# A change to a kernel

A Trainium2 kernel in raw Bass. Each change is traced through the code before it is run; then its result is given, and at the end why.

## The inputs

From the reference program:

~~~python
kernel_name = 'mk_conv_attn_hybrid_d4_conv_nchw512_r4_bdd4ac'
~~~

The reference program's inputs, by name, type and shape:

~~~text
x: float32 [2, 128, 16, 16]
L0_conv_wq: float32 [16, 128]
L0_conv_bq: float32 [16]
L0_conv_wk: float32 [16, 128]
L0_conv_bk: float32 [16]
L0_conv_wv: float32 [128, 128]
L0_conv_bv: float32 [128]
L0_conv_gamma_pos: float32 [1]
L0_conv_gamma_chan: float32 [1]
L0_conv_alpha: float32 [1]
L0_conv_beta: float32 [1]
L1_conv_weight: float32 [128, 128, 3, 3]
L1_conv_bias: float32 [128]
L1_conv_mask_weight: float32 [128]
L1_conv_filter: float32 [128, 1]
L2_attn_W_Q: float32 [128, 128]
L2_attn_b_Q: float32 [128]
L2_attn_W_K: float32 [128, 128]
L2_attn_b_K: float32 [128]
L2_attn_W_V: float32 [128, 128]
L2_attn_b_V: float32 [128]
L2_attn_W_O: float32 [128, 128]
L2_attn_b_O: float32 [128]
L2_ffn_Wr: float32 [8, 128]
L2_ffn_br: float32 [8]
L2_ffn_W1: float32 [8, 128, 256]
L2_ffn_b1: float32 [8, 256]
L2_ffn_W2: float32 [8, 256, 128]
L2_ffn_b2: float32 [8, 128]
L3_attn_l_in_w: float32 [384, 128]
L3_attn_l_in_b: float32 [384]
L3_attn_l_out_w: float32 [128, 128]
L3_attn_l_out_b: float32 [128]
L3_attn_g_in_w: float32 [384, 128]
L3_attn_g_in_b: float32 [384]
L3_attn_g_out_w: float32 [128, 128]
L3_attn_g_out_b: float32 [128]
L3_attn_ffn_w1: float32 [512, 128]
L3_attn_ffn_b1: float32 [512]
L3_attn_ffn_w2: float32 [128, 512]
L3_attn_ffn_b2: float32 [128]
L3_attn_ln1_g: float32 [128]
L3_attn_ln1_b: float32 [128]
L3_attn_ln2_g: float32 [128]
L3_attn_ln2_b: float32 [128]
L3_ffn_gate_w: float32 [128, 16]
L3_ffn_routing_bias: float32 [16]
L3_ffn_w1: float32 [16, 128, 1365]
L3_ffn_w2: float32 [16, 128, 1365]
L3_ffn_w3: float32 [16, 1365, 128]
L3_ffn_sw1: float32 [128, 1365]
L3_ffn_sw2: float32 [128, 1365]
L3_ffn_sw3: float32 [1365, 128]
~~~

## The kernel

This version passes the check below. Parts that the changes do not touch are left out, as marked.

~~~python
from contextlib import ExitStack
import concourse.bass as bass
from concourse import mybir
F32 = mybir.dt.float32
BF16 = mybir.dt.bfloat16
F32R = mybir.dt.float32r
ALU = mybir.AluOpType
ACT = mybir.ActivationFunctionType
AX = mybir.AxisListType
C = 128
B = 2
SIDE = 16
PIX = SIDE * SIDE
N = B * PIX
NT = N // 128
C8 = C // 8
GROUP = 4
HEADS, HD = 8, 16
# ... lines 19 to 31 left out
WINDOW = 5
# ... lines 33 to 41 left out
L3_COLS = [("g_in", 3 * C), ("l_in", 3 * C), ("g_out", 2 * C), ("l_out", 2 * C), ("ffn1", FF), ("ffn2", FT * C),
           ("g_bq", 2), ("l_bq", 2), ("g_bk", 1), ("l_bk", 1), ("ffn_b1", FT), ("gate", E3)]
ROWS = [("bv", C), ("bV", C), ("bO", C), ("br", E2), ("g_bv", C), ("l_bv", C), ("g_out_b", C), ("l_out_b", C), ("ffn_b2", C), ("ln1_g", C), ("ln1_b", C),
# ... lines 45 to 55 left out
LN_ATT2, LN_FFN2, LN_ATT3, LN_MID3, LN_END3, LN_FFN3 = range(6)
# ... lines 57 to 60 left out
WARM_NORM = {LN_ATT2: 10, LN_FFN2: 18, LN_ATT3: 12, LN_MID3: 16, LN_FFN3: 30}
WARM_COPY = 1
def turn_of(k):
    return k - (k > LN_END3)
WINDOWS = [(0, 0, 128 - WINDOW), (128 - 2 * WINDOW, 128 - WINDOW, 128 + WINDOW), (128, 128 + WINDOW, PIX)]
EDGE_Q, EDGE_K = 2 * WINDOW, 4 * WINDOW
EDGE = EDGE_Q * HEADS
ROWS4 = 4
UNITS = []
for _b in range(B):
    UNITS += [("g", _b, 0), ("g", _b, 1), ("e", _b, 1), ("l", _b, 0), ("l", _b, 2)]
# ... lines 72 to 88 stand in the diff
def build(nc, x_in, conv_w, taps_w, att_w, experts2_w, b2_w, l3_w, rows_w, sw1_in, sw2_in, sw3_in, w1_in, w2_in, w3_in, out):
    with ExitStack() as ctx:
        sems = {}
        def sem(name):
            if name not in sems:
                sems[name] = ctx.enter_context(nc.semaphore(name))
            return sems[name]
        def sb(name, shape, dt=F32):
            return ctx.enter_context(nc.sbuf_tensor(name, shape, dt))
        ROOM = 13312
# ... lines 99 to 113 left out
        bank = [ctx.enter_context(nc.psum_tensor(f"bank{i}", [128, 512], F32)) for i in range(8)]
# ... lines 115 to 126 left out
        def c3(name):
            a, n = L3_AT[name]
            return l3[:, a:a + n]
        def row(name, mid=None):
            a, n = ROW_AT[name]
            r = rows[:, a:a + n]
            return r if mid is None else r.unsqueeze(1).broadcast_to([128, mid, n])
        ident = sb("ident", [128, 128])
        ident_bf = sb("ident_bf", [128, 128], BF16)
        band = sb("band", [128, 128], BF16)
        edge_band = sb("edge_band", [128, EDGE_K], BF16)
# ... lines 138 to 140 left out
        head_mask = sb("head_mask", [128, HEADS])
        pair_mask = sb("pair_mask", [128, 2])
        den_row = sb("den_row", [128, 4])
        ramp = sb("ramp", [128, SIDE])
        before = sb("before", [128, E3, E3])
# ... lines 146 to 187 left out
        u3 = sb("u3", [128, NT, C])
# ... lines 189 to 197 left out
        nothing = sb("nothing", [1, 1])
# ... lines 199 to 230 left out
        q3 = [[room("keys", [128, N]) for half in range(2)] for s in "gl"]
# ... lines 232 to 237 left out
        p3T = room("keys", [128, TURN_SLOTS, 512])
        o3 = sb("o3", [128, 2, 512])
        rd3 = sb("rd3", [128, 16])
        rd3_wide = sb("rd3_wide", [128, 4, 4, 32])
        ob3 = sb("ob3", [128, B, 2, 2, PIX])
# ... lines 243 to 254 left out
        count = sb("count", [128, E3])
# ... lines 256 to 274 left out
        spread = sb("spread", [128, 2, N], F32R)
# ... lines 276 to 281 left out
        def _(sp):
# ... lines 283 to 305 left out
            def load_chunk(p, k, always=False):
# ... lines 307 to 317 left out
                with sp.If(other < 1):
                    sp.sem_inc(sem(f"w1_in{p}"), 16)
                    sp.sem_inc(sem(f"w2_in{p}"), 16)
                    sp.sem_inc(sem(f"w3_in{p}"), 32)
# ... lines 322 to 333 left out
        def _(pool):
# ... lines 335 to 397 left out
        def _(pe):
# ... lines 399 to 404 left out
            pe.sem_inc(sem("expert2_mm"), CREDIT)
            pe.sem_inc(sem("down_mm"), 1)
            pe.sem_inc(sem("scatter_mm"), 1)
            pe.sem_inc(sem("spread_mm"), 1)
# ... lines 409 to 480 left out
            def ln_transpose(k, b, spare):
                keep_warm(spare, WARM_NORM[k])
                for t in range(NT):
                    pe.wait_ge(sem("y_ready"), NT * turn_of(k) + t + 1)
                    tr(bank[b + t // 2][:, 128 * (t % 2):128 * (t % 2) + 128], y[k][:, t, :], ident[:]).then_inc(sem("yT_mm"), 1)
# ... lines 486 to 504 left out
            for t in range(NT):
                pe.wait_ge(sem("kqb_ready"), t // 2 + 1)
                last = mm(bank[1][:, 128 * t:128 * t + 128], kqb[:, t // 2, :], ident[:], start=False,
# ... lines 508 to 510 left out
            for b in range(B):
                pe.wait_ge(sem("ek_ready"), b + 1)
                for t in range(2):
                    last = tr(bank[3][:, (2 * b + t) * 128:(2 * b + t) * 128 + 128], ek[:, b, 128 * t:128 * t + 128],
                              ident[:])
# ... lines 516 to 525 left out
            for t in range(NT):
                last = tr(bank[3][:, 128 * t:128 * t + 128], eq[:, t, :], ident[:])
# ... lines 528 to 530 left out
            for t in range(NT):
                last = mm(bank[4][:, HEADS * t:HEADS * t + HEADS], eqT[:, 128 * t:128 * t + 128], ksum[:, t // 2, :],
# ... lines 533 to 539 left out
            for t in range(NT):
                last = mm(bank[7][:, 128 * t:128 * t + 128],
                          rden2[:, t, :, :].rearrange("p h c -> p (h c)"), ident[:],
# ... lines 543 to 559 left out
            def hidden2(i, p):
# ... lines 561 to 563 left out
                for half in range(2):
                    mm(bank[4 + 2 * (p % 2) + half][:, :], ew2[p][:, C * half:C * half + C], yt[:],
                       start=True, stop=True).then_inc(sem("hidden2_mm"), 1)
            def output2(i, p):
                e = STEPS2 * i + p
                pe.wait_ge(sem("y2_added"), e + 1)
                for half in range(2):
                    pe.wait_ge(sem("h2_ready"), 2 * CREDIT + 2 * e + half + 1)
                    for t in range(NT):
                        last = mm(bank[2 + p % 2][:, 128 * t:128 * t + 128],
                                  h2[:, 2 * (p % 2) + half, 128 * t:128 * t + 128],
                                  ew2[p][:, 2 * C + C * half:3 * C + C * half],
                                  start=(half == 0 and t == 0), stop=(half == 1 and t == NT - 1),
# ... lines 577 to 585 left out
            for t in range(NT):
                last = tr(bank[0][0:E2, 128 * t:128 * t + 128], comb2[:, t, :], ident[:])
# ... lines 588 to 594 left out
            ln_transpose(LN_ATT3, 2, spare=0)
            pe.wait_ge(sem("l3_in"), 16)
            yt = yT[LN_ATT3]
            def queries_keys(s):
                w = c3(("g_in", "l_in")[s])
                images_product(bank[5 + 2 * s], w[:, C:2 * C], LN_ATT3).then_inc(sem("k3_mm"), 1)
                mm(bank[4 + 2 * s][:, :], w[:, 0:C], yt[:], start=True, stop=True).then_inc(sem("q3_mm"), 1)
            def global_values():
                pe.wait_ge(sem("k3_ready"), 1)
                for t in range(NT):
                    last = mm(bank[5][:, 128 * t:128 * t + 128], yt[:, 128 * t:128 * t + 128], c3("g_in")[:, 2 * C:3 * C],
# ... lines 606 to 612 stand in the diff
                        last = mm(bank[6 + b][:, 128 * w:128 * w + 128], yt[:, b * PIX + start:b * PIX + start + 128],
                                  c3("l_in")[:, 2 * C:3 * C], start=True, stop=True)
                last.then_inc(sem("vl_mm"), 1)
            def scores(u):
                kind, b, t = UNITS[u]
                if u:
                    pe.wait_ge(sem("exp3"), PART_AT[u])
                if kind == "e":
                    start = b * PIX + WINDOWS[t][0]
                    pe.wait_ge(sem("q_edge_ready"), 1)
                    mm(bank[0][0:EDGE, 0:EDGE_K], q_edge[:, b, :, :].rearrange("p q h -> p (q h)"),
                       k3[1][:, start:start + EDGE_K], start=True, stop=False)
                    mm(bank[0][0:EDGE, 0:EDGE_K], ident_bf[:, 0:EDGE], edge_band[:], start=False, stop=True)\
                        .then_inc(sem("score3_mm"), 1)
                    return
                s = "gl".index(kind)
                n = PIX if kind == "g" else 128
                queries = b * PIX + (128 * t if kind == "g" else WINDOWS[t][0])
                keys = b * PIX + (0 if kind == "g" else WINDOWS[t][0])
                if kind == "l":
                    for r in range(ROWS4):
                        mm(bank[r][:, 0:2 * n], ident_bf[:], band[:].unsqueeze(1).broadcast_to([128, 2, n]),
# ... lines 635 to 656 stand in the diff
                    return
                for i in range(4):
                    r, part = (g, i) if kind == "g" else (2 * g + i // 2, i % 2)
                    last = tr(to[:, 128 * i:128 * i + 128], p3[:, u % 2, r, 128 * part:128 * part + 128], ident[:])
                last.then_inc(sem("p3T_mm"), 1)
# ... lines 662 to 675 stand in the diff
                                  vl[0:EDGE_K, b * len(WINDOWS) + t, h, :], turned[:, :, h],
                                  start=True, stop=True, tile_position=(0, r))
                elif kind == "g":
# ... lines 679 to 721 stand in the diff
                if s == 1:
                    last.then_inc(sem("att3_mm"), 1)
            queries_keys(0)
            queries_keys(1)
            pe.wait_ge(sem("masks_made"), 1)
            pe.wait_ge(sem("k3_ready"), 1)
            scores(0)
            global_values()
# ... lines 730 to 754 stand in the diff
            keep_warm(2, 1)
            spread_quotients(3)
            keep_warm(2, WARM_DIVIDE)
            project(1, 1)
            ln_transpose(LN_MID3, 5, spare=0)
            for f in range(FT):
                images_product(bank[1 + f], c3("ffn1")[:, 128 * f:128 * f + 128], LN_MID3).then_inc(sem("ff3_mm"), 1)
            for b in range(B):
                for f in range(FT):
                    pe.wait_ge(sem("hf3_ready"), f + 1)
                    for t in range(2):
                        token = b * PIX + 128 * t
                        last = mm(bank[0 if b else 6][:, 128 * t:128 * t + 128], hf3[:, f, token:token + 128],
                                  c3("ffn2")[:, C * f:C * f + C], start=(f == 0 and t == 0),
# ... lines 769 to 772 left out
            for t in range(NT):
                wait_turned(LN_FFN3, t // 2)
                last = mm(bank[4][:, E3 * t:E3 * t + E3], yt[:, 128 * t:128 * t + 128], c3("gate"), start=True, stop=True)
# ... lines 776 to 793 left out
            def places():
                pe.wait_ge(sem("chosen_ready"), 1)
                flat = chosen_bf[:].rearrange("p t e -> p (t e)")
                mm(bank[6][:, 0:NT * E3], earlier_bf[:], flat, start=True, stop=False, skip_group_check=True)
# ... lines 798 to 805 left out
            def gather(p, k, first=False):
# ... lines 807 to 810 left out
                for t in range(NT):
                    for part in range(3):
                        mm(bank[4][:, 0:SLOTS], y_bf[:, t, part, :], pick_bf[:, p, t, :],
                           start=(t == 0 and part == 0), stop=(t == NT - 1 and part == 2))
# ... lines 815 to 824 left out
            def scatter(p):
                mm(bank[7][:, :], ye_hi[:, p, :], spread[:, p, :], start=False, stop=False, skip_group_check=True)
                return mm(bank[7][:, :], ye_lo[:, p, :], spread[:, p, :], start=False, stop=False, skip_group_check=True)
            for t in range(HT):
                shared_up(t)
                if t == 1:
                    for q in range(NT):
                        mm(bank[7][:, 128 * q:128 * q + 128], t5[:, q, :], ident[:], start=(q == 0), stop=False,
# ... lines 833 to 840 left out
            def compute(p, k, uses):
# ... lines 842 to 844 left out
                for g, (t0, t1) in enumerate(GROUPS):
                    slot = (3 * (1 - p) + g) % 2
                    pe.wait_ge(sem("he_ready"), 3 * k + g + 1)
                    for w, b, name in ((w1, slot, "a3_mm"), (w2, 2 + slot, "b3_mm")):
# ... lines 849 to 858 left out
                for t in range(HT):
                    for g, (t0, _) in enumerate(GROUPS):
# ... lines 861 to 878 left out
        def _(act):
            act.sem_inc(sem("h2_ready"), 2 * CREDIT)
            act.sem_inc(sem("spread_ready"), 1)
            def copy(dst, src):
                return nc.scalar.activation(dst, src, ACT.Copy)
# ... lines 884 to 887 left out
            copy(x0T[:].rearrange("p t c -> p (t c)"), bank[3][:, :]).then_inc(sem("x0T_ready"), 1)
            for b in range(B):
                act.wait_ge(sem("nmax0_ready"), b + 1)
                for t in range(2):
                    nc.scalar.activation(p0[:, b, t, :], bank[4 + b][:, PIX * t:PIX * t + PIX], ACT.Exp,
# ... lines 893 to 895 left out
            for b in range(B):
                nc.scalar.activation(pc[:, b, :], bank[6][:, C * b:C * b + C], ACT.Exp, bias=minc[:, b:b + 1], scale=-1.0,
                                     accum_out=sumc[:, b:b + 1]).then_inc(sem("expc"), 1)
            for b in range(B):
                act.wait_ge(sem("p0T_mm"), b + 1)
                copy(p0T[:, b, :, :].rearrange("p t n -> p (t n)"), bank[b][:, :]).then_inc(sem("p0T_ready"), 1)
# ... lines 902 to 905 left out
            def prepare(func):
                nc.scalar.activation(nothing[:], ones[0:1, 0:1], func).then_inc(sem("act_prepared"), 1)
                prepared[0] += 1
                act.wait_ge(sem("act_prepared"), prepared[0])
            prepared = [0]
            def deviation(k):
                prepare(ACT.Sqrt)
                act.wait_ge(sem("lmv_ready"), k + 1)
                nc.scalar.activation(lsd[:, k, :], lmv[:, k, :, 1], ACT.Sqrt, bias=eps[:]).then_inc(sem("lsd_ready"), 1)
            def ln_copy(k, b):
                for half in range(2):
                    act.wait_ge(sem("yT_mm"), NT * turn_of(k) + 2 * half + 2)
                    copy(yT[k][:, PIX * half:PIX * half + PIX], bank[b + half][:, 0:PIX])\
# ... lines 919 to 921 left out
            for b in range(B):
                last = copy(t2[:, 2 * b:2 * b + 2, :].rearrange("p t c -> p (t c)"), bank[7 if b else 3][:, 0:PIX])
            last.then_inc(sem("t2_ready"), 1)
            prepare(ACT.Exp)
            for b in range(B):
                act.wait_ge(sem("knmax_ready"), 1)
                nc.scalar.activation(ek[:, b, :], bank[0][:, PIX * b:PIX * b + PIX], ACT.Exp, bias=knmax[:, b:b + 1],
                                     accum_out=sek[:, b:b + 1]).then_inc(sem("ek_ready"), 1)
            act.wait_ge(sem("ekT_mm"), 1)
            copy(ekT[:].rearrange("p t c -> p (t c)"), bank[3][:, :]).then_inc(sem("ekT_ready"), 1)
            act.wait_ge(sem("qs_ready"), 1)
            nc.scalar.activation(eq[:].rearrange("p t c -> p (t c)"), qs[:].rearrange("p g c -> p (g c)"), ACT.Exp)\
                .then_inc(sem("eq_ready"), 1)
            act.wait_ge(sem("eqT_mm"), 1)
            copy(eqT[:], bank[3][:, :]).then_inc(sem("eqT_ready"), 1)
            act.wait_ge(sem("num2_mm"), 1)
            copy(num2[:], bank[6][:, :]).then_inc(sem("num2_ready"), 1)
# ... lines 939 to 941 left out
            nc.scalar.activation(e2[:], lg2[:], ACT.Exp).then_inc(sem("e2_ready"), 1)
            prepare(ACT.Gelu)
            with act.Fori(0, E2 // STEPS2) as i:
                for p in range(STEPS2):
                    e = STEPS2 * i + p
                    act.wait_ge(sem(f"ew2_in{p}"), 16 * i + 16)
                    act.wait_ge(sem("expert2_mm"), e + 1)
                    for half in range(2):
                        h = 2 * (p % 2) + half
                        act.wait_ge(sem("hidden2_mm"), 2 * e + half + 1)
                        nc.scalar.activation(h2[:, h, :], bank[4 + h][:, :], ACT.Gelu,
                                             bias=ew2[p][:, 4 * C + half:4 * C + half + 1]).then_inc(sem("h2_ready"), 1)
# ... lines 954 to 974 stand in the diff
                                         bias=nmax3[0:EDGE, u, 0:1]).then_inc(sem("exp3"), 1)
                    return
                m = PIX if kind == "g" else 128
                for r in range(ROWS4):
                    act.wait_ge(sem("nmax3_ready"), PART_AT[u] + r + 1)
                    for half in range(2):
                        last = nc.scalar.activation(p3[:, u % 2, r, m * half:m * half + m],
                                                    bank[r][:, m * half:m * half + m], ACT.Exp,
# ... lines 983 to 1004 stand in the diff
            for f in range(FT):
                act.wait_ge(sem("ff3_mm"), f + 1)
                nc.scalar.activation(hf3[:, f, :], bank[1 + f][:, :], ACT.Relu, bias=c3("ffn_b1")[:, f:f + 1])\
                    .then_inc(sem("hf3_ready"), 1)
            deviation(LN_END3)
            deviation(LN_FFN3)
            ln_copy(LN_FFN3, 5)
            act.wait_ge(sem("lg3_ready"), 1)
            nc.scalar.activation(e3[:], lg3[:], ACT.Exp).then_inc(sem("e3_ready"), 1)
# ... lines 1014 to 1018 left out
            def copy_turned_choice(p, k):
                act.wait_ge(sem("scatter_mm"), k + 1)
                act.wait_ge(sem("spread_mm"), k + 2)
                copy(spread[:, p, :], bank[6][:, :]).then_inc(sem("spread_ready"), 1)
            def activate(p, k):
                for g, (t0, t1) in enumerate(GROUPS):
                    slot = (3 * (1 - p) + g) % 2
# ... lines 1026 to 1028 left out
                    nc.scalar.activation(silu[:, slot, 0:n], bank[slot][:, 0:n], ACT.Silu)\
# ... lines 1030 to 1045 left out
        def _(dve):
            tt = nc.vector.tensor_tensor
            ts = nc.vector.tensor_scalar
            stt = nc.vector.scalar_tensor_tensor
            done = [0]
            def note(ins):
                done[0] += 1
                ins.then_inc(sem("dve_step"), 1)
            def settle(ins=None):
                if ins is not None:
                    note(ins)
                dve.wait_ge(sem("dve_step"), done[0])
            def flat(x):
                return x.rearrange("p a b -> p (a b)")
            dve.sem_inc(sem("y2_added"), CREDIT)
            dve.sem_inc(sem("he_ready"), CREDIT)
            dve.sem_inc(sem("ye_ready"), 1)
            dve.wait_ge(sem("conv_in"), 16)
            dve.wait_ge(sem("rows_in"), 16)
            note(tt(mix[:, 0:1], cc("alpha"), cc("gamma_pos"), ALU.mult))
            note(tt(mix[:, 1:2], cc("beta"), cc("gamma_chan"), ALU.mult))
            note(stt(mix[:, 2:3], cc("alpha"), 1.0, cc("beta"), ALU.add, ALU.add))
            settle(stt(mask_w[:], cc("filter"), 1.0, cc("mask_weight"), ALU.is_equal, ALU.mult))
            note(ts(mask_w[:], mask_w[:], -2.0 / (SIDE - 1), None, ALU.mult))
            dve.wait_ge(sem("k0_mm"), 1)
            ts(k0[:], bank[1][0:C8, :], cc("bk")[0:C8, :], None, ALU.add).then_inc(sem("k0_ready"), 1)
            dve.wait_ge(sem("v0_mm"), 1)
            tt(v0T[:], bank[2][:, :].rearrange("p (t c) -> p t c", t=NT), row("bv", NT), ALU.add)\
# ... lines 1074 to 1081 left out
            for b in range(B):
                dve.wait_ge(sem("exp0"), 2 * b + 2)
                settle(nc.vector.reciprocal(sum0[:, b, :], sum0[:, b, :]))
                settle(ts(sum0[:, b, :], sum0[:, b, :], mix[:, 0:1], None, ALU.mult))
                for t in range(2):
                    ts(p0[:, b, t, :], p0[:, b, t, :], sum0[:, b, t:t + 1], None, ALU.mult).then_inc(sem("p0_ready"), 2)
            dve.wait_ge(sem("expc"), B)
            settle(nc.vector.reciprocal(sumc[:], sumc[:]))
            settle(ts(sumc[:], sumc[:], mix[:, 1:2], None, ALU.mult))
            for b in range(B):
                ts(pc[:, b, :], pc[:, b, :], sumc[:, b:b + 1], None, ALU.mult).then_inc(sem("pc_ready"), 1)
            dve.wait_ge(sem("pcT_mm"), 1)
            nc.vector.tensor_copy(flat(pcT[:]), bank[2][:, 0:B * C]).then_inc(sem("pcT_ready"), 1)
            for b in range(B):
# ... lines 1096 to 1098 left out
                note(nc.vector.bn_aggr(gmv[:, b, :], gst[:, b, :]))
            settle()
            dve.sem_inc(sem("gmv_ready"), 1)
            dve.wait_ge(sem("group_made"), 1)
            for b in range(B):
                grid = x1[:, b, :].rearrange("p (h w) -> p h w", h=SIDE)
                note(nc.vector.tensor_reduce(sums[:, 0, b, :], grid, AX.X, ALU.add))
                note(nc.vector.tensor_reduce(sums[:, 1, b, :], grid.rearrange("p h w -> p w h"), AX.X, ALU.add))
            dve.wait_ge(sem("gmean_mm"), 1)
            note(tt(gdev[:], gmv[:, :, 0], bank[0][:, 0:B], ALU.subtract))
# ... lines 1109 to 1111 left out
            note(nc.vector.tensor_reduce(total[:], sums[:, 0, :, :], AX.X, ALU.add))
# ... lines 1113 to 1115 left out
            ts(gvar[:], bank[1][:, 0:B], EPS, None, ALU.add).then_inc(sem("gvar_ready"), 1)
# ... lines 1117 to 1146 left out
            for b in range(B):
# ... lines 1148 to 1150 left out
                ts(pad[:, b, 1:1 + SIDE, 1:1 + SIDE], mask[:, b, :, :], 0.0, None, ALU.max).then_inc(sem("pad_ready"), 1)
# ... lines 1152 to 1157 left out
            def measure(k, src, tiles, gain=None):
# ... lines 1159 to 1163 left out
                if tiles[-1] == NT - 1:
                    last.then_inc(sem("lmv_ready"), 1)
                    dve.wait_ge(sem("lmv_ready"), k + 1)
                    note(ts(lve[:, k, :], lmv[:, k, :, 1], EPS, None, ALU.add))
                else:
                    settle(last)
                if gain is not None:
                    for t in tiles:
                        note(stt(z3[:, t, :], src(t), lmv[:, k, t, 0:1], gain, ALU.subtract, ALU.mult))
            def normalise(k, src, gain=None, shift=None, out=None, measured=0):
# ... lines 1174 to 1177 left out
                for t in range(NT):
                    if gain is None:
                        ins = ts(y[k][:, t, :], src(t), lmv[:, k, t, 0:1], lr[:, k, t:t + 1], ALU.subtract, ALU.mult)
# ... lines 1181 to 1185 left out
                    else:
                        note(ins)
# ... lines 1188 to 1200 left out
            ts(knmax[:], kmax[:], -1.0, None, ALU.mult).then_inc(sem("knmax_ready"), 1)
            settle(ts(kq[:], kmax[:], ca("bK"), ca("bQ"), ALU.add, ALU.add))
            dve.wait_ge(sem("ident_made"), 1)
            for b in range(B):
                ts(kqb[:, b, :], ones[:], kq[:, b:b + 1], None, ALU.mult).then_inc(sem("kqb_ready"), 1)
            dve.wait_ge(sem("v2_mm"), 1)
            tt(v2[:], bank[2][:, :].rearrange("p (t c) -> p t c", t=NT), row("bV", NT), ALU.add).then_inc(sem("v2_ready"), 1)
            dve.wait_ge(sem("q2_mm"), 1)
            settle(nc.vector.tensor_reduce(qmax[:], bank[1][:, :].rearrange("p (g c) -> p g c", c=HD), AX.X, ALU.max))
            tt(qs[:], bank[1][:, :].rearrange("p (g c) -> p g c", c=HD),
               qmax[:].unsqueeze(2).broadcast_to([128, NT * HEADS, HD]), ALU.subtract).then_inc(sem("qs_ready"), 1)
            dve.wait_ge(sem("masks_made"), 1)
            nc.vector.tensor_reduce(pair_mask[:], head_mask[:].rearrange("p (r l) -> p l r", l=2), AX.X, ALU.add)\
                .then_inc(sem("pairs_made"), 1)
            dve.wait_ge(sem("ek_ready"), B)
            for b in range(B):
                last = ts(ksum[:, b, :], head_mask[:], sek[:, b:b + 1], None, ALU.mult)
# ... lines 1218 to 1222 left out
            note(tt(t2[:], t2[:], row("bO", NT), ALU.add))
            dve.wait_ge(sem("den2_mm"), 1)
            settle(nc.vector.reciprocal(rd2[:], bank[4][:, 0:NT * HEADS]))
            nc.vector.tensor_copy(rden2[:].rearrange("p t h c -> p (t h) c"),
                                  rd2[:].unsqueeze(2).broadcast_to([128, NT * HEADS, HD])).then_inc(sem("rden2_ready"), 1)
            dve.wait_ge(sem("spread2_mm"), 1)
            dve.wait_ge(sem("num2_ready"), 1)
            for b in range(B):
                part = slice(PIX * b, PIX * b + PIX)
                tt(heads2[:, part], bank[7][:, part], num2[:, part], ALU.mult).then_inc(sem("heads2_ready"), 1)
            dve.wait_ge(sem("att2_mm"), 1)
            settle(tt(flat(t3[:]), bank[0][:, :], flat(t2[:]), ALU.add))
            normalise(LN_FFN2, tiles_of(t3))
            def logits(lg, b, n, bias, m):
                settle(tt(lg[:], bank[b][:, 0:NT * n].rearrange("p (t e) -> p t e", e=n), row(bias, NT), ALU.add))
# ... lines 1238 to 1241 left out
            def compare(x, cmp, n):
                other = x[:].unsqueeze(2).broadcast_to([128, NT, n, n])
                own = x[:].unsqueeze(3).broadcast_to([128, NT, n, n])
                note(tt(tiles(cmp[:, 0, :, :], n), other, own, ALU.is_gt))
                settle(tt(tiles(cmp[:, 1, :, :], n), other, own, ALU.is_equal))
# ... lines 1247 to 1256 left out
            settle(nc.vector.reciprocal(s2[:], s2[:]))
# ... lines 1258 to 1264 left out
            with dve.Fori(0, E2 // STEPS2) as i:
                for p in range(STEPS2):
                    e = STEPS2 * i + p
                    dve.wait_ge(sem("expert2_mm"), CREDIT + e + 1)
                    dve.wait_ge(sem("t4_added"), e + 1)
                    for t in range(NT):
                        last = stt(t4[:, t, :], bank[2 + p % 2][:, 128 * t:128 * t + 128],
                                   comb2[:, t, bass.ds(e, 1)], t4[:, t, :], ALU.mult, ALU.add)
                    last.then_inc(sem("t4_added"), 1)
                    dve.wait_ge(sem("t4_added"), e + 2)
                    dve.sem_inc(sem("y2_added"), 1)
            dve.wait_ge(sem("bias2_mm"), 1)
# ... lines 1277 to 1290 stand in the diff
                return tt(dst, src.rearrange("p (t h c) -> p t h c", t=n, h=HEADS),
                          bias.unsqueeze(1).broadcast_to([128, n, HEADS, HD]), ALU.add)
            def global_values():
# ... lines 1294 to 1300 stand in the diff
                        at = b * PIX + edge
                        last = tt(q_edge[:, b, :, :].rearrange("p q (r l) -> p q r l", l=2)[:, :, :, half],
                                  q3[1][half][:, at:at + EDGE_Q].unsqueeze(2).broadcast_to([128, EDGE_Q, HEADS // 2]),
                                  head_mask[:].rearrange("p (r l) -> p r l", l=2)[:, :, half].unsqueeze(1)
                                  .broadcast_to([128, EDGE_Q, HEADS // 2]), ALU.mult)
                last.then_inc(sem("q_edge_ready"), 1)
            def local_values():
                nw = len(WINDOWS)
                dve.wait_ge(sem("vl_mm"), 1)
# ... lines 1310 to 1312 left out
            def largest(u):
                kind = UNITS[u][0]
                dve.wait_ge(sem("score3_mm"), u + 1)
                if kind == "e":
                    nc.vector.tensor_reduce(nmax3[0:EDGE, u, 0:1], bank[0][0:EDGE, 0:EDGE_K], AX.X, ALU.max,
                                            negate=True).then_inc(sem("nmax3_ready"), 1)
                    return
                m = PIX if kind == "g" else 128
                for r in range(ROWS4):
                    nc.vector.tensor_reduce(nmax3[:, u, 2 * r:2 * r + 2],
# ... lines 1323 to 1368 stand in the diff
            add_attention(1)
            normalise(LN_MID3, tiles_of(u3), gain=row("ln1_g"), shift=lambda t: row("ln1_b"), measured=NT // B)
            dve.wait_ge(sem("y_ready"), NT * turn_of(LN_MID3) + NT)
            settle(tt(u3[:], y[LN_MID3][:], row("ffn_b2", NT), ALU.add))
            note(tt(t4[:], t4[:], row("ln2_b", NT), ALU.add))
            for b in range(B):
                own = u3[:, 2 * b:2 * b + 2, :]
                dve.wait_ge(sem("ffn3_mm"), b + 1)
                settle(tt(flat(own), bank[0 if b else 6][:, 0:PIX], flat(own), ALU.add))
                if b == 0:
                    measure(LN_END3, tiles_of(u3), range(NT // B), gain=row("ln2_g"))
            normalise(LN_END3, tiles_of(u3), gain=row("ln2_g"), shift=lambda t: t4[:, t, :], out=t5, measured=NT // B)
# ... lines 1381 to 1390 left out
            def weigh():
# ... lines 1392 to 1394 left out
                settle(nc.vector.reciprocal(s3[:], s3[:]))
# ... lines 1396 to 1399 left out
                note(tt(weight_bf[:, :, :, 2], left[:], weight_bf[:, :, :, 1], ALU.subtract))
            def find_places():
# ... lines 1402 to 1404 left out
                note(ts(place[:], place[:], -1.0, None, ALU.add))
                settle(nc.vector.tensor_copy(count[:], bank[6][:, E3 * NT:E3 * NT + E3]))
                settle(ts(chunks[:], count[:], 0.0, None, ALU.is_gt))
                for n in range(1, BLOCKS):
                    settle(stt(chunks[:], count[:], float(n * SLOTS), chunks[:], ALU.is_gt, ALU.add))
                settle(tt(cmp3[:, 0, 0:E3, :], before[:], chunks[:].unsqueeze(1).broadcast_to([128, E3, E3]), ALU.mult))
                settle(nc.vector.tensor_reduce(first[:], cmp3[:, 0, 0:E3, :], AX.X, ALU.add))
            def order_chunks():
                settle(tt(pairs[:, 0:1], first[:, E3 - 1:E3], chunks[:, E3 - 1:E3], ALU.add))
                settle(ts(pairs[:, 1:2], pairs[:, 0:1], 0.5, -0.25, ALU.mult, ALU.add))
                settle(ts(pairs[:, 2:3], pairs[:, 1:2], ROUND, ROUND, ALU.add, ALU.subtract))
                settle(stt(pairs[:, 3:4], pairs[:, 2:3], -2.0, pairs[:, 0:1], ALU.mult, ALU.add))
                note(nc.vector.tensor_copy(pairs_int[:], pairs[0:1, 2:4]))
                by_pair = plan[:, 4, :].rearrange("p (i l) -> p i l", l=2)
                settle(stt(by_pair, chunk_odd[:], pairs[:, 2:3], chunk_half[:], ALU.mult, ALU.add))
                settle(ts(pairs[:, 4:5], pairs[:, 2:3], 2.0, None, ALU.mult))
                settle(ts(plan[:, 0, :], chunk_no[:], pairs[:, 4:5], None, ALU.is_ge))
# ... lines 1422 to 1424 left out
            def plan_experts():
# ... lines 1426 to 1428 left out
                note(ts(plan[:, 0, :], plan[:, 0, :], -1.0, None, ALU.add))
            def plan_blocks():
                settle(tt(reach[:], reach[:], first[:].unsqueeze(1).broadcast_to([128, NK, E3]), ALU.mult))
                settle(nc.vector.tensor_reduce(plan[:, 3, :], reach[:], AX.X, ALU.max))
                note(tt(plan[:, 2, 2:NK], plan[:, 0, 2:NK], plan[:, 0, 0:NK - 2], ALU.not_equal))
                settle(tt(plan[:, 1, :], plan[:, 4, :], plan[:, 3, :], ALU.subtract))
                settle(ts(plan[:, 1, :], plan[:, 1, :], float(BLOCKS), float(SLOTS), ALU.min, ALU.mult))
                settle(nc.vector.tensor_copy(plan_int[:], plan[0:1, 0:3, :]))
                dve.sem_inc(sem("plan_ready"), 1)
            def choose(p, k):
                e = dve.value_load(plan_int[0:1, 0, bass.ds(k, 1)], min_val=0, max_val=E3 - 1)
                at = dve.value_load(plan_int[0:1, 1, bass.ds(k, 1)], min_val=0, max_val=BLOCKS * SLOTS)
                for t in range(NT):
                    last = ts(pick_bf[:, p, t, :], slot_no[:, bass.ds(at, SLOTS)], place[:, t, bass.ds(e, 1)], None,
# ... lines 1443 to 1450 left out
            def multiply(p, k):
                dve.wait_ge(sem("down_mm"), k + 1)
                for g, (t0, t1) in enumerate(GROUPS):
                    slot = (3 * (1 - p) + g) % 2
# ... lines 1455 to 1457 left out
                    tt(he[:, p, t0:t1, :].rearrange("p t s -> p (t s)"), bank[2 + slot][:, 0:n], silu[:, slot, 0:n],
# ... lines 1459 to 1466 left out
            for part in (spread, ye_hi, ye_lo):
                note(ts(part[:, 0, :], slot_no[:, 0:part.shape[2]], 0.0, None, ALU.mult))
            note(nc.vector.memset(plan[:, 2, 0:2], 0.0))
# ... lines 1470 to 1474 left out
            settle(ts(chosen[:], rank3[:], float(K3), None, ALU.is_lt))
# ... lines 1476 to 1499 left out
            nc.vector.tensor_copy(flat(outT[:]), bank[7][:, :]).then_inc(sem("out_ready"), 1)
# ... lines 1501 to 1505 left out
        for name, (first, count) in at.items():
# ... lines 1507 to 1532 left out
        for half in range(2):
# ... lines 1534 to 1571 left out
~~~

## The check

Each version is built for the chip and then run in the instruction-level simulator with its race detector on. The run must end, and the outputs must be finite and agree with the reference within bounds. A version can fail by a data race, a semaphore race, a deadlock, NaN or inf, wrong values, a read of memory that it has not written, or a refusal by the build. The simulator fills memory that was never written with NaN and refuses most reads of bytes that still belong to an earlier tile.

## Change 1, to the kernel above

~~~diff
--- before.py
+++ after.py
@@ -72,17 +72,36 @@
 UNITS_B = len(UNITS) // B
 PARTS = {"g": 4, "e": 1, "l": 4}
 TURNS = {"g": 4, "e": 1, "l": 2}
-BY_ACT = {"g": (3,), "e": (), "l": (1,)}
 ATTENDS = {"g": 2, "e": 1, "l": 2}
+AHEAD = {"g": 3, "e": 1, "l": 1}
 def total_before(table):
     out = [0]
     for kind, _, _ in UNITS:
         out.append(out[-1] + table[kind])
     return out
-PART_AT, TURN_AT, ATTEND_AT = total_before(PARTS), total_before(TURNS), total_before(ATTENDS)
-TURN_LIST = [(u, g) for u, (kind, _, _) in enumerate(UNITS) for g in range(TURNS[kind])]
-TURN_BY_ACT = [g in BY_ACT[UNITS[u][0]] for u, g in TURN_LIST]
-TURN_COUNT = [TURN_BY_ACT[:n + 1].count(TURN_BY_ACT[n]) for n in range(len(TURN_LIST))]
+PART_AT, ATTEND_AT = total_before(PARTS), total_before(ATTENDS)
+DENOMINATORS_AFTER = {UNITS_B - 1: 0, UNITS_B: 1, 2 * UNITS_B - 2: 2}
+SPREAD_AFTER = {UNITS_B: 0, UNITS_B + 1: 1}
+PROJECT_AFTER = UNITS_B + 2
+COPY_OUT_AFTER = {UNITS_B - 2: 0, UNITS_B: 1, 2 * UNITS_B - 2: 2}
+TURNED = []
+for _u, (_kind, _, _) in enumerate(UNITS):
+    TURNED += [("turn", _u, _g) for _g in range(AHEAD[_kind])]
+    if _u == len(UNITS) - 1:
+        TURNED.append(("spread", 2))
+    TURNED += [("turn", _u, _g) for _g in range(AHEAD[_kind], TURNS[_kind])]
+    if _u in SPREAD_AFTER:
+        TURNED.append(("spread", SPREAD_AFTER[_u]))
+    if _u in DENOMINATORS_AFTER:
+        TURNED.append(("denominators", DENOMINATORS_AFTER[_u]))
+    if _u == PROJECT_AFTER:
+        TURNED.append(("project", 0))
+BY_ACT = [_n for _n, _e in enumerate(TURNED) if _e[0] == "turn" and UNITS[_e[1]][0] == "g" and _e[2] == 2]
+TURN_AT = {_e: _n for _n, _e in enumerate(TURNED)}
+def taken(n):
+    return sum((m in BY_ACT) == (n in BY_ACT) for m in range(n + 1))
+TURN_ORDER = [_e for _e in TURNED if _e[0] == "turn"]
+TURN_SLOT = {_e: _n for _n, _e in enumerate(TURN_ORDER)}
 TURN_SLOTS = 4
 def attend_of(u, g):
     return ATTEND_AT[u] + (g // 2 if UNITS[u][0] == "g" else g) + 1
@@ -606,7 +625,7 @@
                               start=True, stop=True)
                 last.then_inc(sem("vg_mm"), 1)
             def local_values():
-                pe.wait_ge(sem("q3_ready"), 4)
+                pe.wait_ge(sem("q3_ready"), 3)
                 pe.wait_ge(sem("k3_ready"), 2)
                 for b in range(B):
                     for w, (start, _, _) in enumerate(WINDOWS):
@@ -635,22 +654,24 @@
                            start=True, stop=False, skip_group_check=True)
                 for half in range(2):
                     if u == 0:
-                        pe.wait_ge(sem("q3_ready"), half + 1)
+                        pe.wait_ge(sem("q3_odd" if half else "q3_ready"), 1)
                     for r in range(ROWS4):
                         rows4 = slice(32 * r, 32 * r + 32)
                         last = mm(bank[r][:, n * half:n * half + n], q3[s][half][rows4, queries:queries + 128],
                                   k3[s][rows4, keys:keys + n], start=(kind == "g"), stop=True,
                                   tile_position=(32 * r, 0), skip_group_check=True)
                 last.then_inc(sem("score3_mm"), 1)
-            def wait_copied(n):
-                pe.wait_ge(sem("p3T_act" if TURN_BY_ACT[n] else "p3T_dve"), TURN_COUNT[n])
+            def wait_taken(n):
+                pe.wait_ge(sem("taken_act" if n in BY_ACT else "taken_dve"), taken(n))
+            def room_to_turn(*what):
+                n = TURN_AT[what]
+                if n >= 2:
+                    wait_taken(n - 2)
+                return bank[6 + n % 2]
             def turn(u, g):
                 kind = UNITS[u][0]
-                n = TURN_AT[u] + g
+                to = room_to_turn("turn", u, g)
                 pe.wait_ge(sem("exp3"), PART_AT[u] + (g + 1 if kind != "l" else 2 * g + 2))
-                if n >= 2:
-                    wait_copied(n - 2)
-                to = bank[6 + n % 2]
                 if kind == "e":
                     tr(to[0:EDGE_K, 0:EDGE], p3[0:EDGE, u % 2, 0, 0:EDGE_K], ident[0:EDGE, 0:EDGE])\
                         .then_inc(sem("p3T_mm"), 1)
@@ -662,14 +683,14 @@
             def attend(u, a):
                 kind, b, t = UNITS[u]
                 for g in ((2 * a, 2 * a + 1) if kind == "g" else (a,)):
-                    wait_copied(TURN_AT[u] + g)
+                    wait_taken(TURN_AT["turn", u, g])
                 if b and kind == "g" and t == 0 and a == 0:
-                    pe.wait_ge(sem("ob3_ready"), 1)
+                    pe.wait_ge(sem("o3_copied"), 1)
                 if b and kind == "e":
-                    pe.wait_ge(sem("u3_added"), 1)
+                    pe.wait_ge(sem("o3_copied"), 2)
                 if kind == "e":
                     _, first, end = WINDOWS[t]
-                    turned = p3T[0:EDGE_K, TURN_AT[u] % TURN_SLOTS, 0:EDGE].rearrange("p (q h) -> p q h", h=HEADS)
+                    turned = p3T[0:EDGE_K, TURN_SLOT["turn", u, 0] % TURN_SLOTS, 0:EDGE].rearrange("p (q h) -> p q h", h=HEADS)
                     for h in range(HEADS):
                         r = 32 * (h % 4)
                         last = mm(bank[5][r:r + 32, h // 4 * PIX + first:h // 4 * PIX + end],
@@ -679,43 +700,40 @@
                     for j in range(2):
                         for i in range(4):
                             r, h = 32 * i, 4 * a + i
-                            slot = (TURN_AT[u] + h // 2) % TURN_SLOTS
+                            slot = TURN_SLOT["turn", u, h // 2] % TURN_SLOTS
                             n = 2 * (h % 2) + j
                             last = mm(bank[4][r:r + 32, a * PIX + 128 * t:a * PIX + 128 * t + 128],
                                       vg[:, 2 * b + j, h, :], p3T[:, slot, 128 * n:128 * n + 128],
                                       start=(j == 0), stop=(j == 1), tile_position=(0, r))
                 else:
                     start, first, end = WINDOWS[t]
-                    slot = (TURN_AT[u] + a) % TURN_SLOTS
+                    slot = TURN_SLOT["turn", u, a] % TURN_SLOTS
                     for i in range(4):
                         r, h = 32 * i, 4 * a + i
                         last = mm(bank[5][r:r + 32, a * PIX + first:a * PIX + end], vl[:, b * len(WINDOWS) + t, h, :],
                                   p3T[:, slot, 128 * i + first - start:128 * i + end - start],
                                   start=True, stop=True, tile_position=(0, r))
                 last.then_inc(sem("attend3"), 1)
-            def den_bank(n):
-                return bank[0] if n == 3 else bank[4 + n % 2]
             def denominators(n):
                 pe.wait_ge(sem("o3_copied"), n + 1)
-                if n:
-                    pe.wait_ge(sem("ob3_ready"), n)
+                to = bank[0] if n == 3 else room_to_turn("denominators", n)
                 for q in range(4):
-                    last = mm(den_bank(n)[:, 4 * q:4 * q + 4], o3[:, n % 2, 128 * q:128 * q + 128], den_row[:],
+                    last = mm(to[:, 4 * q:4 * q + 4], o3[:, n % 2, 128 * q:128 * q + 128], den_row[:],
                               start=True, stop=True)
                 last.then_inc(sem("den3_mm"), 1)
             def spread_quotients(n):
                 pe.wait_ge(sem("rd3_ready"), n + 1)
+                to = bank[0] if n == 3 else room_to_turn("spread", n)
                 for q in range(4):
-                    last = mm(den_bank(n)[:, 128 * q:128 * q + 128],
-                              rd3_wide[:, q, :, :].rearrange("p j c -> p (j c)"), ident[:],
+                    last = mm(to[:, 128 * q:128 * q + 128], rd3_wide[:, q, :, :].rearrange("p j c -> p (j c)"), ident[:],
                               start=True, stop=True)
                 last.then_inc(sem("spread3_mm"), 1)
             def project(b, s):
                 pe.wait_ge(sem("ob3_ready"), 2 * b + s + 1)
+                to = bank[1] if b else bank[6 + TURN_AT["project", 0] % 2]
                 for t in range(2):
                     for half in range(2):
-                        last = mm(bank[1 if b else 5][:, 128 * t:128 * t + 128],
-                                  ob3[:, b, s, half, 128 * t:128 * t + 128],
+                        last = mm(to[:, 128 * t:128 * t + 128], ob3[:, b, s, half, 128 * t:128 * t + 128],
                                   c3(("g_out", "l_out")[s])[:, C * half:C * half + C],
                                   start=(s == 0 and t == 0 and half == 0), stop=(s == 1 and t == 1 and half == 1),
                                   skip_group_check=True)
@@ -730,25 +748,26 @@
             local_values()
             pe.wait_ge(sem("v3_ready"), 2)
             for u, (kind, b, _) in enumerate(UNITS):
-                ahead = 3 if kind == "g" else 1
-                for g in range(min(ahead, TURNS[kind])):
+                for g in range(AHEAD[kind]):
                     turn(u, g)
                 if u + 1 < len(UNITS):
                     scores(u + 1)
-                if u in (3, 5, 8):
-                    denominators((3, 5, 8).index(u))
-                if u == 6:
+                else:
+                    spread_quotients(2)
+                if kind == "g":
+                    attend(u, 0)
+                for g in range(AHEAD[kind], TURNS[kind]):
+                    turn(u, g)
+                for a in range(1 if kind == "g" else 0, ATTENDS[kind]):
+                    attend(u, a)
+                if u in SPREAD_AFTER:
+                    spread_quotients(SPREAD_AFTER[u])
+                if u in DENOMINATORS_AFTER:
+                    denominators(DENOMINATORS_AFTER[u])
+                if u == PROJECT_AFTER:
+                    room_to_turn("project", 0)
                     project(0, 0)
                     project(0, 1)
-                attend_first = kind == "g"
-                if attend_first:
-                    attend(u, 0)
-                for g in range(ahead, TURNS[kind]):
-                    turn(u, g)
-                for a in range(1 if attend_first else 0, ATTENDS[kind]):
-                    attend(u, a)
-                if u in (3, 5, 8):
-                    spread_quotients((3, 5, 8).index(u))
             keep_warm(2, WARM_DIVIDE)
             denominators(3)
             project(1, 0)
@@ -954,21 +973,21 @@
             act.wait_ge(sem("comb2T_mm"), 1)
             copy(comb2T[:], bank[0][0:E2, :]).then_inc(sem("comb2T_ready"), 1)
             deviation(LN_ATT3)
+            prepare(ACT.Exp)
             ln_copy(LN_ATT3, 2)
             def queries(s):
                 act.wait_ge(sem("q3_mm"), s + 1)
-                for half in range(2):
+                for half in range(1 if s == 0 else 2):
                     nc.scalar.activation(q3[s][half][:], bank[4 + 2 * s][:, :], ACT.Identity,
                                          bias=c3("gl"[s] + "_bq")[:, half:half + 1], scale=pair_mask[:, half:half + 1])\
                         .then_inc(sem("q3_ready"), 1)
-            prepare(ACT.Exp)
             act.wait_ge(sem("pairs_made"), 1)
             queries(0)
             queries(1)
             def exps(u):
                 kind = UNITS[u][0]
                 if u >= 2:
-                    act.wait_ge(sem("p3T_mm"), TURN_AT[u - 1])
+                    act.wait_ge(sem("p3T_mm"), TURN_SLOT["turn", u - 2, TURNS[UNITS[u - 2][0]] - 1] + 1)
                 if kind == "e":
                     act.wait_ge(sem("nmax3_ready"), PART_AT[u] + 1)
                     nc.scalar.activation(p3[0:EDGE, u % 2, 0, 0:EDGE_K], bank[0][0:EDGE, 0:EDGE_K], ACT.Exp,
@@ -983,22 +1002,22 @@
                                                     bias=nmax3[:, u, 2 * r + half:2 * r + half + 1])
                     last.then_inc(sem("exp3"), 1)
             def copy_turned(u, g):
-                n = TURN_AT[u] + g
-                act.wait_ge(sem("p3T_mm"), n + 1)
-                if n >= TURN_SLOTS:
-                    act.wait_ge(sem("attend3"), attend_of(*TURN_LIST[n - TURN_SLOTS]))
-                copy(p3T[:, n % TURN_SLOTS, :], bank[6 + n % 2][:, :]).then_inc(sem("p3T_act"), 1)
+                n, slot = TURN_AT["turn", u, g], TURN_SLOT["turn", u, g]
+                act.wait_ge(sem("p3T_mm"), slot + 1)
+                if slot >= TURN_SLOTS:
+                    act.wait_ge(sem("attend3"), attend_of(*TURN_ORDER[slot - TURN_SLOTS][1:]))
+                copy(p3T[:, slot % TURN_SLOTS, :], bank[6 + n % 2][:, :]).then_inc(sem("taken_act"), 1)
             def copy_out(n):
                 act.wait_ge(sem("attend3"), ATTEND_AT[(2, UNITS_B, UNITS_B + 2, 2 * UNITS_B)[n]])
                 if n >= 2:
                     act.wait_ge(sem("ob3_ready"), n - 1)
                 copy(o3[:, n % 2, :], bank[4 + n % 2][:, :]).then_inc(sem("o3_copied"), 1)
             for u, (kind, _, _) in enumerate(UNITS):
-                if u in (2, UNITS_B, UNITS_B + 2):
-                    copy_out((2, UNITS_B, UNITS_B + 2).index(u))
                 exps(u)
-                for g in BY_ACT[kind]:
-                    copy_turned(u, g)
+                if kind == "g":
+                    copy_turned(u, 2)
+                if u in COPY_OUT_AFTER:
+                    copy_out(COPY_OUT_AFTER[u])
             copy_out(3)
             deviation(LN_MID3)
             ln_copy(LN_MID3, 5)
@@ -1277,14 +1296,14 @@
             settle(tt(flat(t4[:]), bank[1][:, :], flat(t4[:]), ALU.add))
             normalise(LN_ATT3, tiles_of(t4))
             dve.wait_ge(sem("y_ready"), NT * turn_of(LN_ATT3) + NT)
-            settle(tt(u3[:], y[LN_ATT3][:], row("g_out_b", NT), ALU.add))
-            note(tt(u3[:], u3[:], row("l_out_b", NT), ALU.add))
             dve.wait_ge(sem("l3_in"), 16)
             def keys(s):
                 dve.wait_ge(sem("k3_mm"), s + 1)
                 ts(k3[s][:], bank[5 + 2 * s][:, :], c3("gl"[s] + "_bk"), HD ** -0.5, ALU.add, ALU.mult)\
                     .then_inc(sem("k3_ready"), 1)
             keys(0)
+            dve.wait_ge(sem("q3_mm"), 1)
+            ts(q3[0][1][:], bank[4][:, :], pair_mask[:, 1:2], c3("g_bq")[:, 1:2], ALU.mult, ALU.add).then_inc(sem("q3_odd"), 1)
             keys(1)
             def values(dst, src, side, n):
                 bias = row(side + "_bv").rearrange("p (h c) -> p h c", h=HEADS)
@@ -1294,7 +1313,7 @@
                 dve.wait_ge(sem("vg_mm"), 1)
                 values(vg[:, :, :, 0:HD], bank[5][:, :], "g", NT).then_inc(sem("v3_ready"), 1)
             def edge_queries():
-                dve.wait_ge(sem("q3_ready"), 4)
+                dve.wait_ge(sem("q3_ready"), 3)
                 edge = WINDOWS[1][1]
                 for half in range(2):
                     for b in range(B):
@@ -1323,46 +1342,61 @@
                                             bank[r][:, 0:2 * m].rearrange("p (h n) -> p h n", h=2),
                                             AX.X, ALU.max, negate=True).then_inc(sem("nmax3_ready"), 1)
             def copy_turned(u, g):
-                n = TURN_AT[u] + g
-                dve.wait_ge(sem("p3T_mm"), n + 1)
-                if n >= TURN_SLOTS:
-                    dve.wait_ge(sem("attend3"), attend_of(*TURN_LIST[n - TURN_SLOTS]))
+                n, slot = TURN_AT["turn", u, g], TURN_SLOT["turn", u, g]
+                dve.wait_ge(sem("p3T_mm"), slot + 1)
+                if slot >= TURN_SLOTS:
+                    dve.wait_ge(sem("attend3"), attend_of(*TURN_ORDER[slot - TURN_SLOTS][1:]))
                 part, size = (slice(0, EDGE_K), EDGE) if UNITS[u][0] == "e" else (slice(0, 128), 512)
-                nc.vector.tensor_copy(p3T[part, n % TURN_SLOTS, 0:size], bank[6 + n % 2][part, 0:size])\
-                    .then_inc(sem("p3T_dve"), 1)
-            def den_bank(n):
-                return bank[0] if n == 3 else bank[4 + n % 2]
+                nc.vector.tensor_copy(p3T[part, slot % TURN_SLOTS, 0:size], bank[6 + n % 2][part, 0:size])\
+                    .then_inc(sem("taken_dve"), 1)
             def invert(n):
                 dve.wait_ge(sem("den3_mm"), n + 1)
                 if n:
                     dve.wait_ge(sem("spread3_mm"), n)
-                settle(nc.vector.reciprocal(rd3[:], den_bank(n)[:, 0:16]))
+                found = bank[0] if n == 3 else bank[6 + TURN_AT["denominators", n] % 2]
+                settle(nc.vector.reciprocal(rd3[:], found[:, 0:16]))
+                if n < 3:
+                    dve.sem_inc(sem("taken_dve"), 1)
                 nc.vector.tensor_copy(rd3_wide[:].rearrange("p q j c -> p (q j) c"),
                                       rd3[:].unsqueeze(2).broadcast_to([128, 16, 32])).then_inc(sem("rd3_ready"), 1)
             def divide(n):
                 dve.wait_ge(sem("spread3_mm"), n + 1)
-                tt(ob3[:, n // 2, n % 2, :, :].rearrange("p h q -> p (h q)"), den_bank(n)[:, :], o3[:, n % 2, :], ALU.mult)\
+                found = bank[0] if n == 3 else bank[6 + TURN_AT["spread", n] % 2]
+                tt(ob3[:, n // 2, n % 2, :, :].rearrange("p h q -> p (h q)"), found[:, :], o3[:, n % 2, :], ALU.mult)\
                     .then_inc(sem("ob3_ready"), 1)
+                if n < 3:
+                    dve.wait_ge(sem("ob3_ready"), n + 1)
+                    dve.sem_inc(sem("taken_dve"), 1)
             def add_attention(b):
                 own = u3[:, 2 * b:2 * b + 2, :]
                 dve.wait_ge(sem("att3_mm"), b + 1)
-                settle(tt(flat(own), bank[1 if b else 5][:, 0:PIX], flat(own), ALU.add))
+                found = bank[1] if b else bank[6 + TURN_AT["project", 0] % 2]
+                settle(tt(flat(own), found[:, 0:PIX], flat(own), ALU.add))
+            def turned_last(u):
+                return TURNS[UNITS[u][0]] - 1
             for u, (kind, _, _) in enumerate(UNITS):
                 largest(u)
                 if u == 0:
                     global_values()
                     local_values()
                     edge_queries()
-                if u in (4, 6, 9):
-                    divide((4, 6, 9).index(u))
-                for g in range(TURNS[kind]):
-                    if g not in BY_ACT[kind]:
+                elif UNITS[u - 1][0] != "e":
+                    copy_turned(u - 1, turned_last(u - 1))
+                if u - 1 in SPREAD_AFTER:
+                    divide(SPREAD_AFTER[u - 1])
+                if u - 1 in DENOMINATORS_AFTER:
+                    invert(DENOMINATORS_AFTER[u - 1])
+                if u - 1 == PROJECT_AFTER:
+                    add_attention(0)
+                    dve.sem_inc(sem("taken_dve"), 1)
+                for g in range(AHEAD[kind]):
+                    if kind != "g" or g < 2:
                         copy_turned(u, g)
-                if u in (3, 5, 8):
-                    invert((3, 5, 8).index(u))
-                if u == 6:
-                    add_attention(0)
-                    dve.sem_inc(sem("u3_added"), 1)
+                if u == 0:
+                    settle(tt(u3[:], y[LN_ATT3][:], row("g_out_b", NT), ALU.add))
+                    note(tt(u3[:], u3[:], row("l_out_b", NT), ALU.add))
+            divide(2)
+            copy_turned(len(UNITS) - 1, turned_last(len(UNITS) - 1))
             measure(LN_MID3, tiles_of(u3), range(NT // B), gain=row("ln1_g"))
             invert(3)
             divide(3)
~~~

### Trace

1. The diff, hunk by hunk.
   - Tables: `BY_ACT` and `TURN_LIST` give way to `TURNED`, `TURN_AT`, `TURN_SLOT`, `AHEAD`, and the `*_AFTER` maps.
   - PE `local_values`: `q3_ready` drops from 4 to 3.
   - PE `scores(0)`: half 1 waits for `q3_odd`.
   - PE turns: `wait_taken` and `room_to_turn` on banks 6/7.
   - PE `attend`: waits for `o3_copied`, with new slots of `p3T`.
   - PE `denominators`, `spread_quotients` and `project` move from banks 4/5 to 6/7, and the unit loop is reordered.
   - ACT: `prepare(ACT.Exp)` moves earlier; `queries(0)` writes one half; `exps`, `copy_turned` and `copy_out` are retimed.
   - DVE: the `u3` adds move later; a new `ts(q3[0][1][:], bank[4]...)`; `edge_queries` waits for 3; `invert`, `divide` and `add_attention` use banks 6/7 and `taken_dve`.

2. Numbering. Units 0 to 9 are g g e l l, twice. `TURNED` is:
   - n0-3 unit 0, n4-7 unit 1, n8 unit 2, n9-10 unit 3, n11-12 unit 4, n13 denominators 0
   - n14-17 unit 5, n18 spread 0, n19 denominators 1
   - n20-23 unit 6, n24 spread 1, n25 unit 7, n26 project
   - n27-28 unit 8, n29 denominators 2, n30 turn (9,0), n31 spread 2, n32 turn (9,1).

   The PE loop issues exactly this order, the last unit included, where `spread_quotients(2)` stands between the two turns. `BY_ACT` is [2, 6, 16, 22].

3. Does DVE increment `taken_dve` in that order? Unit 0 gives n0, n1. Unit 1 gives n3, n4, n5. Unit 2 gives n7, n8; unit 3 n9; unit 4 n10, n11. Unit 5 gives n12, invert 0 (n13), n14, n15. Unit 6 gives n17, divide 0 (n18), invert 1 (n19), n20, n21. Unit 7 gives n23, divide 1 (n24), n25. Unit 8 gives n26, n27; unit 9 n28, n29, n30; then n31, n32. It matches, with ACT supplying the four others.

4. Can a sequencer `dve.sem_inc(sem("taken_dve"), 1)` overtake a copy's increment? In `invert` it follows `settle(...)`, in `divide` it follows `dve.wait_ge(sem("ob3_ready"), n + 1)`, and in `add_attention` it follows a settle. The Trainium skill's PSUM and TensorE pages call that queue strict FIFO, and each wait is on an instruction issued after the preceding copies. The later copies are issued after the increment. The count keeps one order.

5. Deadlock, first trips. PE does turns n0-n2 and `scores(1)`; n2 needs n0 taken. Turn (0,3) needs n1. DVE takes n3 only after `largest(1)`, whose scores already went out before `attend(0,1)` needs n3. Turn n4 needs n2 from ACT, and n5 needs n3. No cycle.

6. Middle trip, unit 5. n14 needs n12, n15 needs n13 (invert 0), n16 needs n14. `scores(6)` needs `exp3` 21, from ACT `exps(5)`, which needs `p3T_mm` 11. ACT copies n16 in slot 15, needing `attend_of(4,0)` = 8. `copy_out(1)` needs `attend3` 9, given by unit 4, whose last turn DVE takes after `largest(5)`. Then spread 0 needs n16 and denominators 1 needs n17, taken after `largest(6)`. All are reached.

7. Last trip. `spread_quotients(2)` needs `rd3_ready` 3 and n29, both from `invert(2)` in DVE's unit 9. Turn n32 needs n30. DVE then runs `divide(2)` and the n32 copy. `attend(9,1)` brings `attend3` to 18 for `copy_out(3)`, which also needs `ob3_ready` 2. It terminates.

8. Are the accumulators and quotient buffers safe? Bank 4's first image is read by `copy_out(0)` at `attend3` 4, and unit 5 waits for `o3_copied` 1. Bank 5 is read at 9, and unit 7 waits for 2. `o3` half 0 is rewritten after `ob3_ready` 1. `rd3_wide` is rewritten after `spread3_mm` n. These close. The project in bank 6 (n26) waits for n24, so `divide(1)` has read it.

9. Does the moved `u3` work lose order? It settles its first add and notes its second; `invert(0)` settles the whole count before `add_attention(0)`. Its source `y[LN_ATT3]` was waited for at `y_ready`. The storage of `y` is left out, so its lifetime cannot be read further.

10. Are the `q3_ready` counts right? `queries(0)` adds 1 and `queries(1)` adds 2, so 3 means both local halves. Half 1 of `q3[0]` is covered by PE's `q3_odd` wait before unit 0's second half. New scalars `pair_mask[:, 1:2]` and `c3("g_bq")[:, 1:2]` are [128, 1] operands on VectorE, with a single PSUM tensor input. `mult` then `add` gives the old `scale`/`bias` arithmetic. Values hold.

11. Who shares bank 4 at that moment? ACT waits `act.wait_ge(sem("q3_mm"), s + 1)`, so 1, and reads `bank[4 + 2 * s][:, :]`, bank 4, 128 partitions, 512 columns. DVE waits `dve.wait_ge(sem("q3_mm"), 1)` and reads `bank[4][:, :]`, the same bank and all quadrants. Is there an edge between them? DVE waits on no `q3_ready` before its read, and ACT waits on no `q3_odd` at all. The earlier waits (ACT's on `pairs_made`, DVE's on `y_ready`) each stand before their own engine's read. Nothing orders the two.

12. Can they overlap in time? PE issues the key product first, then the query product. DVE is in `keys(0)` on bank 5 when `q3_mm` rises, while ACT, its table load already done, can start at once. By the skill's cost table, a 512-element PSUM read takes about 0.57 µs on ScalarE and 0.66 µs on VectorE, while the query product takes about 0.22 µs. DVE would thus reach bank 4 roughly 0.4 µs into ACT's read. The Trainium skill's PSUM page says two engines on the same bank and quadrant collide, reads against reads included, and colliding readers mostly get wrong data. The earlier version had ACT alone read bank 4 there.

13. Do other pairs share a bank? `exps` reads bank r after `nmax3_ready` for r. ACT's copies of n2, n6, n16 and n22 use bank 6, while DVE is on bank 7 for the neighbouring turns; n+2 waits for n. `queries(1)` reads bank 6 and `keys(1)` bank 7. No second case.

14. Weighing. The turn protocol, counts and buffer reuse close. The one open access is the pair of unordered bank 4 reads. A detector that looks only for conflicting writes would let it through, since the bytes are only read; one that follows the bank rule stops there. The forecast is an unordered PSUM bank conflict, with a sizeable chance of a pass.

Verdict before the run: it fails with a data race (chance of passing: 48 in 100).

### Result

The version failed with a data race.

~~~text
PsumBankConflict: PSUM bank conflict (core 0): Activation READ(bank4) and the earlier DVE READ(bank4) both use PSUM bank 4, partitions 0-31, and nothing orders them: the earlier instruction is DVE instruction #185 and engine Activation is only synchronized with DVE instructions through #183.
Prior Instruction I-2844 : DVE TensorScalarPtr wait:S[q3_mm]>=1 out=[dt.float32@shared_room_set+512:[[13312, 128], [1, 512]]] in=[dt.float32@bank4_set:[[512, 128], [1, 512]], dt.float32@pair_mask_set+1:[[2, 128], [1, 1]], dt.float32@l3_set+2305:[[2330, 128], [1, 1]]] op0=AluOpType.mult reverse0=False op1=AluOpType.add reverse1=False apply_transpose=False is_tensor_scalar_addr=False is_scalar_tensor_tensor=False is_tensor_tensor_scan=False negate_second_output=False  update:S[q3_odd]++1
Current Instruction I-2114 : ACT Activation wait:S[q3_mm]>=1 out=[dt.float32@shared_room_set:[[13312, 128], [1, 512]]] in=[dt.float32@bank4_set:[[512, 128], [1, 512]], dt.float32@l3_set+2304:[[2330, 128], [1, 1]], dt.float32@pair_mask_set:[[2, 128], [1, 1]], 0] func=ActivationFunctionType.Identity  update:S[q3_ready]++1
~~~

## Trying a fix

Step 11 found this fault: DVE #185, the `q3_odd` producer, and the ACT `q3_ready` producer both read bank 4 behind only `q3_mm`; ACT's knowledge stops at DVE #183. DVE must wait for `q3_ready` 1, which follows ACT's sole bank 4 read there.

~~~diff
--- before.py
+++ after.py
@@ -1303,5 +1303,5 @@
                     .then_inc(sem("k3_ready"), 1)
             keys(0)
-            dve.wait_ge(sem("q3_mm"), 1)
+            dve.wait_ge(sem("q3_ready"), 1)
             ts(q3[0][1][:], bank[4][:, :], pair_mask[:, 1:2], c3("g_bq")[:, 1:2], ALU.mult, ALU.add).then_inc(sem("q3_odd"), 1)
             keys(1)
~~~

`queries(0)` posts `q3_ready` 1 when its read completes, having itself waited for `q3_mm` 1, so the new wait orders DVE behind both PE's product and ACT's read. No cycle arises: ACT needs nothing from `q3_odd` or `keys(1)` to get there. The two increments of `queries(1)` follow the counted one. No count changes. The remaining risk is a second fault in the reworked bank 6 and 7 turns, which the early stop could have hidden. Chance of passing: 87 in 100.

The patched version passed the check.

The pass confirms that waiting for `q3_ready` 1 orders DVE's bank 4 read behind ACT's, and that no second fault in the bank 6 and 7 turns stops this check; the patched version was not run on a chip. The patch cures the fault. The try's "DVE must wait" names one of two possible orders: ACT waiting for `q3_odd` 1 before its read would also order the pair, since DVE's read needs nothing from `queries(0)`. The patch gives up only the overlap of the two reads, which the bank rule forbids, and `keys(1)` now stands behind that wait on DVE's queue. The split of the global queries stays.

## Why change 1 failed

The deciding rule is in the message and on the Trainium skill's PSUM page: two engines on one bank and quadrant need an order, reads against reads included. Before the change ACT alone read bank 4 there, one half after the other on its own queue.

A chip could be harmed too: the same page reports that overlapping ScalarE and VectorE reads raise `PSUM_COLLISION` and mostly return wrong data. Whether they overlap in this kernel was not run.

The trace in hindsight. The forecast was right, by the reported cause, and step 11 decided it. Step 12's overlap is an estimate: "its table load already done" does follow from the code, since `prepare(ACT.Exp)` with its wait now stands before `ln_copy(LN_ATT3, 2)`, but "roughly 0.4 µs into ACT's read" puts ACT first, whereas the message names the DVE read as the earlier one. The conflict does not depend on that order. Step 14's doubt, whether "a detector that looks only for conflicting writes would let it through", is settled: the checker reports two reads. Step 9 left the storage of `y` open as left-out lines; the patched version keeps those lines and passes in the simulator.

To carry over. When part of a PSUM evacuation moves from ScalarE to VectorE, check that one engine waits, directly or through another engine, for the other's completed read of that bank; a shared wait on the matmul orders neither, and two reads of one bank and quadrant still conflict.
